# A change to a kernel

A Trainium2 kernel in raw Bass. Each change is traced through the code before it is run; then its result is given, and at the end why.

## The inputs

From the reference program:

~~~python
kernel_name = 'mk_decoder_postln_d1_seqx_r8_881c36'
~~~

The reference program's inputs, by name, type and shape:

~~~text
x: float32 [64, 128, 128]
ctx_768: float32 [64, 120, 96]
mask_BxS2_bf1: bool [64, 120]
L0_attn_Wq: float32 [128, 128]
L0_attn_Wk: float32 [128, 128]
L0_attn_Wv: float32 [128, 128]
L0_xattn_g_norm: float32 [128]
L0_xattn_null_kv: float32 [2, 64]
L0_xattn_Wq: float32 [128, 1024]
L0_xattn_Wkv: float32 [96, 2048]
L0_xattn_Wout: float32 [1024, 128]
L0_xattn_g_out: float32 [128]
L0_ffn_Wg: float32 [8, 128]
L0_ffn_W1: float32 [8, 128, 512]
L0_ffn_W2: float32 [8, 256, 128]
~~~

## The kernel

This version passes the check below. Parts that the changes do not touch are left out, as marked.

~~~python
from contextlib import ExitStack
import concourse.bass as bass
from concourse import mybir
F32 = mybir.dt.float32
F32R = mybir.dt.float32r
BF16 = mybir.dt.bfloat16
I32 = mybir.dt.int32
U8 = mybir.dt.uint8
ALU = mybir.AluOpType
ACT = mybir.ActivationFunctionType
AX_X = mybir.AxisListType.X
B, T, D = 64, 128, 128
S2, C = 120, 96
H, E = 16, 64
KEYS = S2 + 1
GB = 4
NG = B // GB
HH = H // 2
HB = HH // 2
HP = H // 2
# ... lines 21 to 26 left out
MASKED = -float(2 ** 100)
# ... lines 28 to 35 left out
class Chain:
# ... lines 37 to 44 left out
    def link(self, ins):
        ins.then_inc(self.sem, 1)
        self.n += 1
        if self.loop is None:
            self.eng.wait_ge(self.sem, self.n)
        else:
            i, start, per, _ = self.loop
            self.eng.wait_ge(self.sem, i * per + (self.n - start * per))
def wait(eng, sem, value):
    if not isinstance(value, int) or value > 0:
        eng.wait_ge(sem, value)
def decoder(nc, x, xT_in, ctxT_in, mask, wqT_s, wkT_s, wv_s, g_norm, null_kv, wq_c, wkv, wout, g_out, wgT_in, w1, w2, out):
    with ExitStack() as stack:
        def sb(name, shape, dt=F32):
            return stack.enter_context(nc.sbuf_tensor(name, shape, dt))
        def pair(name):
# ... lines 61 to 66 left out
        ps_s, ps_t, ps_v, ps_w = pair("ps_scores"), pair("ps_turned"), pair("ps_values"), pair("ps_work")
        W, F = 0, 1
        ident = sb("ident", [128, 128])
        causal = sb("causal", [T, T])
        before = sb("before", [128, 128], BF16)
# ... lines 72 to 82 left out
        wq_hi, wq_lo = sb("wq_hi", [D, H * E], F32R), sb("wq_lo", [D, H * E], F32R)
        wk_hi, wk_lo = sb("wk_hi", [C, H * E], F32R), sb("wk_lo", [C, H * E], F32R)
        wv_hi, wv_lo = sb("wv_hi", [C, H * E], F32R), sb("wv_lo", [C, H * E], F32R)
        wout_sb = sb("wout_sb", [128, H * E // 128, D])
# ... lines 87 to 103 left out
        mv1 = sb("mv1", [T, GB, 2])
        rs1, rn1 = sb("rs1", [T, GB]), sb("rn1", [T, 2, GB])
        lnt = sb("lnt", [T, 3, GB])
# ... lines 107 to 110 left out
        qT = sb("qT", [128, HP, GB, T])
        kT = sb("kT", [128, HP, GB, KEYS])
        V = [sb(f"V{i}", [KEYS, H, E]) for i in range(2)]
        top = sb("top", [T, 2, HB])
        shifted = [sb(f"shifted{i}", [T, 2, HB, KEYS]) for i in range(2)]
        P = [sb(f"P{i}", [T, H, KEYS]) for i in range(2)]
# ... lines 117 to 124 left out
        x2 = routed[:, 0, :, 0:D]
        x2T = sb("x2T", [D, GB, T])
        logits = sb("logits", [T, GB, X])
        m12 = sb("m12", [T, 2, GB])
        eq, L2 = sb("eq", [T, GB, X]), sb("L2", [T, GB, X])
        r12 = sb("r12", [T, 2, GB])
        oh = sb("oh", [T, 2, GB, X])
        picked = sb("picked", [T, GB, X], BF16)
        dlt, ex, gate = sb("dlt", [T, GB]), sb("ex", [T, GB]), sb("gate", [T, 2, GB])
        pos, taken = sb("pos", [T, GB, X]), sb("taken", [T, X])
        at = sb("at", [T, 2, GB, X])
        place, first, over = sb("place", [T, 2, GB]), sb("first", [T, 2, GB]), sb("over", [T, 2, GB])
        slot_f = sb("slot_f", [T, 2, GB])
# ... lines 138 to 144 stand in the diff
                       sA_done sV_done sS_done sPT_done sPV_done x1T_done x2T_done logits_done rank_done
                       shifted_done totals_done out_centred out_var r2_done
                       sS_masked r1_done r1_var x1_done x2_done picked_done rank_read slots_done dlt_done r2_var
                       probs_done probs_normed v_kept PT_kept a_kept OT_kept
                       sA_kept sV_kept sP_done sPT_kept x1T_kept x2T_kept logits_kept ex_done
                       out_rstd x1_rstd x1_norm x2_rstd x1_saved x1T_split ctxT_split
                       dve_chain pool_chain act_chain waited""".split():
            s[name] = sem(name)
        with ExitStack() as early:
            def eb(name, shape, dt=F32):
                return early.enter_context(nc.sbuf_tensor(name, shape, dt))
            wqT_a, wkT_a = eb("wqT_a", [D, D]), eb("wkT_a", [D, D])
            wq_f, wk_f, wv_f = eb("wq_f", [D, H * E]), eb("wk_f", [C, H * E]), eb("wv_f", [C, H * E])
# ... lines 158 to 177 left out
        rs3, nb3 = [sb(f"rs3_{i}", [T, GB]) for i in range(TRING)], [sb(f"nb3_{i}", [T, GB]) for i in range(TRING)]
        lne3 = [lnt[:, i, :] for i in range(2)]
        block = stack.enter_context(nc.Block())
        def live(g, k):
            if not isinstance(g, int):
                return True, True, True
            c = GB * g + k
            return c < B, 1 <= c <= B, 2 <= c < B + 2
        def more(g):
            return not isinstance(g, int) or g + 1 < NG
        def routes(g):
            return not isinstance(g, int) or 1 <= g <= NG
        def places(g):
# ... lines 191 to 196 stand in the diff
            group(1)
            with eng.Fori(2, NG - 1) as g:
                if chain:
                    chain.enter(g, 2, links)
                group(g)
            if chain:
                chain.leave(NG - 3)
            group(NG - 1)
            group(NG)
        def alone(eng):
            eng.sem_inc(s["waited"], 1)
        def scatter_count(t, par):
            return t * 32 + (64 - 32 * par)
        def heads4(ps, rows, width):
            return ps[:rows, :, 0:HB * width].rearrange("p b (h e) -> p b h e", h=HB)
        @block.sync
        def _(sp):
# ... lines 214 to 218 left out
            sp.dma_start(wk_f[:], wkv[:, 0:H * E]).then_inc(s["wk_in"], 16)
            sp.dma_start(g_col[:], g_norm.rearrange("(d o) -> d o", o=1)).then_inc(s["wq_in"], 16)
            sp.dma_start(wq_f[:], wq_c).then_inc(s["wq_in"], 16)
            sp.dma_start(x_raw[:], x[0:GB].rearrange("b t d -> t b d")).then_inc(s["x_in"], 16)
            for half in range(2):
                sp.dma_start(mask_u8[B * half:B * (half + 1), :], mask).then_inc(s["mask_in"], 16)
                sp.dma_start(null_k[E * half:E * (half + 1), :], null_kv[0].rearrange("(e o) -> e o", o=1)).then_inc(s["mask_in"], 16)
            sp.dma_start(wv_f[:], wkv[:, H * E:2 * H * E]).then_inc(s["wv_in"], 16)
            for i in range(2):
                sp.dma_start(V[i][S2:KEYS], null_kv[1:2, :].unsqueeze(1).broadcast_to([1, H, E])).then_inc(s["small_in"], 16)
            sp.dma_start(wgT[:], wgT_in).then_inc(s["small_in"], 16)
            sp.dma_start(g_out_bc[:], g_out.rearrange("(o d) -> o d", o=1).broadcast_to([T, D])).then_inc(s["small_in"], 16)
            sp.dma_start(wout_sb[:], wout.rearrange("(j p) d -> p j d", p=128)).then_inc(s["wout_in"], 16)
            def preset_slots():
                sp.wait_ge(s["unused_set"], 1)
# ... lines 234 to 239 left out
            def flat_of(dram, i):
                part = dram[i:i + 1] if isinstance(i, int) else dram[bass.ds(i, 1)]
# ... lines 242 to 245 left out
            def load_x(g):
                sp.wait_ge(s["r1_done"], g)
                part = x[g * GB:(g + 1) * GB] if isinstance(g, int) else x[bass.ds(g * GB, GB)]
                sp.dma_start(x_raw[:], part.rearrange("b t d -> t b d")).then_inc(s["x_in"], 16)
            def load_ctx(g):
                sp.wait_ge(s["ctxT_split"], g)
# ... lines 252 to 255 left out
            def group(g):
                ahead = not isinstance(g, int) or g + 2 < NG
                if isinstance(g, int) and g == 0:
                    preset_slots()
                if ahead:
                    load_xT(g + 2)
                if routes(g):
                    sp.wait_ge(s["x2_done"], g)
                    of = slice((g - 1) * GB, g * GB) if isinstance(g, int) else bass.ds((g - 1) * GB, GB)
                    sp.dma_start(ys_by_token[:, of, 0, :], x2).then_inc(s["x2_saved"], 16)
                if ahead:
# ... lines 267 to 270 left out
            sp.dma_start(w1_all[:], w1.rearrange("e d f -> d e f")).then_inc(s["ffn_in"], 16)
            sp.dma_start(w2_all[:], w2.rearrange("e (i p) d -> p e i d", p=128)).then_inc(s["ffn_in"], 16)
            group(1)
            preset_results(1)
            with sp.Fori(2, NG - 2) as g:
                group(g)
            group(NG - 2)
            group(NG - 1)
            group(NG)
            sp.wait_ge(s["scattered"], 16 * 2 * GB * NG)
            sp.wait_ge(s["xs_filled"], 16 * SLOTS // FILL_ROWS)
            def rows_of(dram, t):
                part = dram[t * SG:(t + 1) * SG] if isinstance(t, int) else dram[bass.ds(t * SG, SG)]
                return part.rearrange("(p r) d -> p r d", p=128)
            def expert_pair(i):
                for u in range(2 * GPX):
                    t = 2 * GPX * i + u
                    if not isinstance(t, int) or t >= RING:
# ... lines 289 to 293 left out
            def results_of(t):
                return ys_by_token[:, t * GB:(t + 1) * GB] if isinstance(t, int) else ys_by_token[:, bass.ds(t * GB, GB)]
            def tokens_of(dram, t):
                part = dram[t * GB * T:(t + 1) * GB * T] if isinstance(t, int) else dram[bass.ds(t * (GB * T), GB * T)]
# ... lines 298 to 304 left out
            def token_groups(i, more=True):
                for u in range(TRING):
                    t = TRING * i + u
                    if more:
                        sp.wait_ge(s["r3_summed"], t + 1)
                        load_y(t + TRING, u)
                    if not (isinstance(t, int) and t == 0):
# ... lines 312 to 317 left out
            with sp.Fori(1, NG // TRING - 1) as i:
                token_groups(i)
            token_groups(NG // TRING - 1, more=False)
            store(NG - 1, TRING - 1)
            for u in range(TRING):
                sp.wait_ge(s[f"out_saved{u}"], 16 * NG // TRING)
        @block.gpsimd
        def _(pool):
            chain = Chain(pool, s["pool_chain"])
            chain.link(pool.memset(ident[:], 0.0))
            pool.affine_select(out=ident[:], in_=ident[:], pattern=[[-1, 128]], compare_op=ALU.not_equal,
                               fill=1.0, base=0, channel_multiplier=1).then_inc(s["ident_set"], 1)
            pool.wait_ge(s["ident_set"], 1)
            def split_ctx(g):
                pool.wait_ge(s["ctx_in"], g * 16 + 16)
                alone(pool)
                pool.tensor_copy(ctxT_hi[:], ctxT[:]).then_inc(s["ctx_hi_set"], 1)
                pool.wait_ge(s["ctx_hi_set"], g + 1)
                alone(pool)
                pool.tensor_tensor(ctxT_lo[:], ctxT[:], ctxT_hi[:].bitcast(F32), ALU.subtract).then_inc(s["ctxT_split"], 1)
            def select(g):
                alone(pool)
# ... lines 340 to 347 stand in the diff
            for half in range(2):
                chain.link(pool.affine_select(out=ident_b[:], in_=ident_b[:], pattern=[[-1, B]], compare_op=ALU.not_equal,
                                              fill=1.0, base=-B * half, channel_multiplier=1))
            chain.link(pool.memset(zeros[:], 0.0))
            chain.link(pool.memset(unused[:], 0.0))
            pool.memset(taken[:], 0.0).then_inc(s["zero_set"], 1)
            split_ctx(0)
            select(0)
            for t in (before, ones_b):
                chain.link(pool.memset(t[:], 1.0))
            chain.link(pool.affine_select(out=before[:], in_=before[:], pattern=[[1, 128]], compare_op=ALU.is_gt,
                                          fill=0.0, base=0, channel_multiplier=-1))
            for e in range(X):
                chain.link(pool.memset(rev[:, e:e + 1], float(X - e)))
            for j in range(2):
                chain.link(pool.memset(routed[:, j, :, D + 2], float(1 - j)))
            pool.memset(top[:], 0.0).then_inc(s["consts"], 1)
            def rsqrt(dst, var, plus):
# ... lines 366 to 380 stand in the diff
            alone(pool)
            pool.tensor_tensor(wv_lo[:], wv_f[:], wv_hi[:].bitcast(F32), ALU.subtract).then_inc(s["wv_split"], 1)
            def norm_probs(m, par, half):
                pool.wait_ge(s["totals_done"], m)
                alone(pool)
                part = P[par][:, HH * half:HH * (half + 1), :]
                pool.tensor_tensor(part, part, rec[half][:].unsqueeze(2).broadcast_to([T, HH, KEYS]),
                                   ALU.mult).then_inc(s["probs_normed"], 1)
            def scatter(b):
                for j in range(2):
                    pool.indirect_dma_start(
                        out=xs_d, out_offset=bass.IndirectOffsetOnAxis(ap=slot[:, j, b:b + 1], axis=0),
                        in_=routed[:, j, b, :], in_offset=None, bounds_check=SLOTS - 1,
                        oob_is_err=False).then_inc(s["scattered"], 16)
            def group(g):
                for k in range(GB):
                    c, p, q = live(g, k)
                    cnt = 2 * GB * g + 2 * k
# ... lines 399 to 429 stand in the diff
                        pool.tensor_copy(x1_late[:], x1[:, 1:GB, :]).then_inc(s["x1_saved"], 1)
                    if k == 3 and routes(g):
                        pool.wait_ge(s["x2_done"], g)
                        alone(pool)
                        chain.link(pool.tensor_copy(routed[:, 1, :, 0:D], x2))
            all_groups(pool, group, chain, POOL_LINKS)
            pool.wait_ge(s["slots_done"], NG)
            for b in range(GB):
                scatter(b)
            pool.wait_ge(s["ys_filled"], 16 * TOKENS // FILL_ROWS)
            pool.wait_ge(s["x2_saved"], 16 * NG)
            def expert_pair(i):
# ... lines 442 to 453 left out
            def token_groups(i):
                for u in range(TRING):
                    t = TRING * i + u
                    pool.wait_ge(s["r3_var"], t + 1)
                    if not isinstance(t, int) or t >= TRING:
                        pool.wait_ge(s["out_ready"], t - (TRING - 1))
                    rsqrt(rs3[u][:], mv3[u][:, :, 1], lne3[u % 2]).then_inc(s["r3_rstd"], 1)
            token_groups(0)
            with pool.Fori(1, NG // TRING) as i:
                chain.enter(i, 1, TRING)
                token_groups(i)
            chain.leave(NG // TRING - 1)
        @block.scalar
        def _(act):
            def copy(dst, src, **kw):
                return nc.scalar.activation(dst, src, ACT.Copy, **kw)
            def self_AV(g):
                act.wait_ge(s["sA_done"], g + 1)
                copy(sA[:].rearrange("p b t -> p (b t)"), ps_w[:, F, :]).then_inc(s["sA_kept"], 1)
                act.wait_ge(s["sV_done"], g + 1)
                copy(sV[:].rearrange("p b t -> p (b t)"), ps_w[:, W, :]).then_inc(s["sV_kept"], 1)
            def self_exp(g):
                act.wait_ge(s["sS_masked"], g + 1)
                for b in range(GB):
                    last = nc.scalar.activation(sP[:, b, :], sS[:, b, :], ACT.Exp, bias=s_nmax[:, b:b + 1],
                                                accum_out=s_sum[:, b:b + 1])
                last.then_inc(s["sP_done"], 1)
            def self_PT(g):
                act.wait_ge(s["sPT_done"], g + 1)
                copy(sPT[:].rearrange("p b t -> p (b t)"), ps_w[:, F, :]).then_inc(s["sPT_kept"], 1)
# ... lines 484 to 490 stand in the diff
                        copy(kT[:, i, :, 0:S2], bank(i)[:, 0:GB * S2].rearrange("p (b j) -> p b j", b=GB)).then_inc(s["a_kept"], 1)
                    else:
                        copy(qT[:, i - HP].rearrange("p b t -> p (b t)"), bank(i)).then_inc(s["a_kept"], 1)
            act.wait_ge(s["wk_in"], 16)
            copy(wk_hi[:], wk_f[:]).then_inc(s["wk_his"], 1)
            self_AV(0)
# ... lines 497 to 505 stand in the diff
                                     shifted[half][:].rearrange("p b h j -> p (b h j)"), ACT.Exp,
                                     scale=(rn1[:, 0, k:k + 1])).then_inc(s["probs_done"], 1)
            def keep_PT(cnt, half):
                act.wait_ge(s["PT_done"], cnt + (half - 1))
                copy(PT[:].rearrange("p h t -> p (h t)"), ps_t[:KEYS].rearrange("p b n -> p (b n)")).then_inc(s["PT_kept"], 1)
            def keep_OT(cnt, half):
                act.wait_ge(s["pv_done"], cnt + (half - 1))
                copy(OT[:, HB * half:HB * (half + 1), :].rearrange("p j t -> p (j t)"), ps_v[:, half, :]).then_inc(s["OT_kept"], 1)
            def group(g):
                for k in range(GB):
                    c, p, q = live(g, k)
                    cnt = 2 * GB * g + 2 * k
                    if k == 0 and c:
                        act.wait_ge(s["x1_norm"], g + 1)
                        if p:
# ... lines 521 to 535 stand in the diff
                        self_exp(g + 1)
                    if p:
                        keep_PT(cnt, 1)
                    if k == 0 and more(g):
                        self_AV(g + 1)
                    if k == 1 and more(g):
                        self_PT(g + 1)
                    if k == 2 and routes(g):
                        act.wait_ge(s["x2T_done"], g)
                        copy(x2T[:].rearrange("p b t -> p (b t)"), ps_w[:, W, :]).then_inc(s["x2T_kept"], 1)
                    if k == 3 and more(g):
                        turn_x1(g + 1)
                    if k == 3 and more(g):
                        keep_kq(g + 1, range(0, 4))
                    if c and not (k == 3 and more(g)):
                        exp_half(cnt, k, 1)
                    if p:
                        keep_OT(cnt, 1)
                    if k == 3 and more(g):
                        keep_kq(g + 1, range(4, 7))
                        exp_half(cnt, k, 1)
                    if k == 3 and more(g):
                        keep_kq(g + 1, range(7, H))
# ... lines 559 to 562 left out
            def rows_hi(t):
                act.wait_ge(s["xgT_done"], t + 1)
                copy(xgT_hi[:], ps_t[:, 0, :]).then_inc(s["xg_hi_kept"], 1)
            def weights_hi(e, par):
                one = slice(e, e + 1) if isinstance(e, int) else bass.ds(e, 1)
                copy(w2_e[par][:], w2_all[:, one].rearrange("p o i d -> p (o i) d"))
                copy(w1_hi[par][:], w1_all[:, one].rearrange("p o f -> p (o f)")).then_inc(s["w1_hi_kept"], 1)
            def expert_pair(i):
                for u in range(2 * GPX):
                    t = 2 * GPX * i + u
                    act.wait_ge(s["inp_done"], t + 1)
                    if not isinstance(t, int) or t >= 1:
                        act.wait_ge(s["hid_done"], t)
                    nc.scalar.activation(act_u, ps_v[:], ACT.Gelu).then_inc(s["gelu_done"], 1)
                    if not (isinstance(t, int) and t + 1 == X * GPX):
                        rows_hi(t + 1)
                    e = 2 * i + (u // GPX + 1)
                    if u % GPX == 1 and not (isinstance(e, int) and e == X):
                        weights_hi(e, (u // GPX + 1) % 2)
            act.wait_ge(s["ffn_in"], 16 * 2)
# ... lines 583 to 588 left out
            def token_groups(i):
                for u in range(TRING):
                    t = TRING * i + u
                    act.wait_ge(s["nb_set"], t + 1)
                    if not isinstance(t, int) or t >= TRING:
# ... lines 594 to 599 left out
            with act.Fori(1, NG // TRING) as i:
                token_groups(i)
        @block.vector
        def _(dve):
            chain = Chain(dve, s["dve_chain"])
            v = nc.vector
            dve.wait_ge(s["zero_set"], 1)
            v.tensor_scalar(unused[:, :, D:D + 1].bitcast(I32), unused[:, :, D:D + 1], 1.0, float(SKIP), ALU.mult,
                            ALU.add).then_inc(s["unused_set"], 1)
            dve.wait_ge(s["setup_qk"], 1)
            v.tensor_scalar(wqk[:], ps_s[:, 1, 0:D], float(D) ** -0.5, None, ALU.mult).then_inc(s["setup_done"], 1)
            dve.wait_ge(s["wk_his"], 1)
            v.tensor_tensor(wk_lo[:], wk_f[:], wk_hi[:].bitcast(F32), ALU.subtract).then_inc(s["wk_split"], 1)
            dve.wait_ge(s["wq_in"], 16 * 2)
            v.tensor_scalar(wq_f[:], wq_f[:], g_col[:, 0:1], float(E) ** -0.5, ALU.mult, ALU.mult).then_inc(s["wq_scaled"], 1)
            def self_mask(g):
                dve.wait_ge(s["sS_done"], g + 1)
                chain.link(v.tensor_tensor(sS[:], ps_w[:, F, :].rearrange("p (b t) -> p b t", b=GB),
                                           causal[:].unsqueeze(1).broadcast_to([T, GB, T]), ALU.add))
                v.tensor_reduce(s_nmax[:], sS[:], AX_X, ALU.max, negate=True).then_inc(s["sS_masked"], 1)
            def self_residual(g):
# ... lines 621 to 623 left out
                for b in range(GB):
                    last = v.scalar_tensor_tensor(r1[:, b, :], ps_w[:, F, T * b:T * (b + 1)], s_rec[:, b:b + 1],
                                                  x_raw[:, b, :], ALU.mult, ALU.add)
                last.then_inc(s["r1_done"], 1)
            def self_stats(g):
                dve.wait_ge(s["r1_done"], g + 1)
                for b in range(GB):
                    last = v.bn_stats(st6[:, b, :], r1[:, b, :])
                chain.link(last)
                alone(dve)
                for b in range(GB):
                    last = v.bn_aggr(mv1[:, b, :], st6[:, b, :])
                last.then_inc(s["r1_var"], 1)
            def x1T_rest(g):
                dve.wait_ge(s["x1T_kept"], g + 1)
                v.tensor_tensor(x1T_lo[:].rearrange("p b t -> p (b t)"), ps_w[:, F, :],
                                x1T_hi[:].rearrange("p b t -> p (b t)").bitcast(F32), ALU.subtract).then_inc(s["x1T_split"], 1)
            def self_apply(g):
                dve.wait_ge(s["x1_rstd"], g + 1)
                for b in range(GB):
# ... lines 644 to 650 stand in the diff
            dve.wait_ge(s["mask_in"], 16 * 4)
            chain.link(v.tensor_copy(mask_f[:], mask_u8[:]))
            v.tensor_scalar(mask_b[:, 0:S2], mask_f[:], 1.0, -MASKED, ALU.subtract, ALU.mult).then_inc(s["mask_set"], 1)
            v.tensor_copy(kT[:, :, :, S2:KEYS], null_k[:].unsqueeze(1).unsqueeze(1).broadcast_to([128, HP, GB, 1])).then_inc(s["null_set"], 1)
            self_residual(0)
# ... lines 656 to 661 stand in the diff
                    last = v.tensor_scalar(result_row[:, j, b:b + 1], ps_s[:, 0, 0:1], float(K2 * B), float(K2 * b + j),
                                           ALU.mult, ALU.add)
            last.then_inc(s["rows_set"], 1)
            dve.wait_ge(s["rows_set"], 1)
            def shift(c, cnt, half, p):
                dve.wait_ge(s["scores_done"], cnt + (half + 1))
                scores = heads4(ps_s, T, KEYS)
                chain.link(v.tensor_reduce(top[:], scores, AX_X, ALU.max))
                if p:
                    dve.wait_ge(s["probs_done"], cnt + (half - 1))
                v.tensor_tensor(shifted[half][:], scores, top[:].unsqueeze(3).broadcast_to([T, 2, HB, KEYS]),
                                ALU.subtract).then_inc(s["shifted_done"], 1)
            def sum_probs(m, par, half):
# ... lines 675 to 679 left out
            def route_top2(g):
                dve.wait_ge(s["logits_kept"], g)
                revs = rev[:].unsqueeze(1).broadcast_to([T, GB, X])
                for j in range(2):
# ... lines 684 to 689 left out
                    if j == 0:
                        chain.link(v.scalar_tensor_tensor(L2[:], oh[:, 0], MASKED, logits[:], ALU.mult, ALU.add))
                v.tensor_tensor(picked[:], oh[:, 0], oh[:, 1], ALU.add).then_inc(s["picked_done"], 1)
                v.tensor_tensor(dlt[:], m12[:, 1, :], m12[:, 0, :], ALU.subtract).then_inc(s["dlt_done"], 1)
            def route_ranks(g):
                dve.wait_ge(s["rank_done"], g)
                ranks = ps_w[:, F, 0:(GB + 1) * X].rearrange("p (b e) -> p b e", e=X)
                chain.link(v.tensor_tensor(pos[:], ranks[:, 0:GB, :], taken[:].unsqueeze(1).broadcast_to([T, GB, X]), ALU.add))
                v.tensor_tensor(taken[:], taken[:], ranks[:, GB, :], ALU.add).then_inc(s["rank_read"], 1)
            def route_slots(g):
# ... lines 700 to 706 left out
                v.tensor_scalar(first[:], r12[:], -float(CAP), float(X * CAP), ALU.mult, ALU.add)
                chain.link(v.tensor_scalar(over[:], place[:], float(CAP), None, ALU.is_ge))
                chain.link(v.tensor_tensor(slot_f[:], first[:], place[:], ALU.add))
                v.tensor_scalar(routed[:, :, :, D + 1], gate[:], 1.0, None, ALU.mult)
                v.tensor_scalar(routed[:, :, :, D].bitcast(I32), result_row[:], 1.0, None, ALU.mult)
                v.scalar_tensor_tensor(slot[:], over[:], float(SKIP), slot_f[:], ALU.mult, ALU.add).then_inc(s["slots_done"], 1)
                dve.wait_ge(s["slots_done"], g)
                chain.link(v.tensor_scalar(result_row[:], result_row[:], float(K2 * GB), None, ALU.add))
            def group(g):
                for k in range(GB):
                    c, p, q = live(g, k)
                    cnt = 2 * GB * g + 2 * k
                    if p:
                        sum_probs(cnt, (k + 1) % 2, 1)
                    if k == 3 and more(g):
                        self_stats(g + 1)
                    if c:
                        shift(c, cnt, 0, p)
                    if k == 2 and routes(g):
                        dve.wait_ge(s["x2_rstd"], g)
                        if not isinstance(g, int) or g >= 2:
# ... lines 728 to 733 left out
                    if q:
                        dve.wait_ge(s["wout_done"], GB * g + (k - 1))
                        chain.link(v.bn_stats(st_o[:], ps_w[:, W, 0:D]))
# ... lines 737 to 739 left out
                        v.scalar_tensor_tensor(centred[:], ps_w[:, W, 0:D], mv_o[:, 0:1], g_out_bc[:], ALU.subtract,
                                               ALU.mult).then_inc(s["out_centred"], 1)
                    if k == 3 and more(g):
                        dve.wait_ge(s["x1_saved"], g + 1)
                        self_apply(g + 1)
                    if k == 1 and more(g):
                        self_mask(g + 1)
                    if k == 0 and places(g):
                        route_ranks(g - 1)
                    if c:
                        sum_probs(cnt + 1, k % 2, 0)
                    if k == 3 and more(g):
# ... lines 752 to 769 left out
                    if c:
                        shift(c, cnt, 1, p)
                    if k == 0 and places(g):
                        route_slots(g - 1)
                    if k == 2 and more(g):
# ... lines 775 to 780 left out
            route_ranks(NG)
            route_slots(NG)
            def rows_lo(t):
                dve.wait_ge(s["xg_hi_kept"], t + 1)
                v.tensor_tensor(xgT_lo[:], ps_t[:, 0, :], xgT_hi[:].bitcast(F32), ALU.subtract).then_inc(s["xg_lo_kept"], 1)
            def weights_lo(e, par):
                dve.wait_ge(s["w1_hi_kept"], e + 1)
                alone(dve)
                one = slice(e, e + 1) if isinstance(e, int) else bass.ds(e, 1)
                v.tensor_tensor(w1_lo[par][:], w1_all[:, one].rearrange("p o f -> p (o f)"), w1_hi[par][:].bitcast(F32),
                                ALU.subtract).then_inc(s["w_split"], 1)
            def keep_y(t, u):
                dve.wait_ge(s["y_done"], t + 1)
                if not isinstance(t, int) or t >= 2:
# ... lines 795 to 801 left out
            def expert_pair(i):
                for u in range(2 * GPX):
# ... lines 804 to 806 left out
                    v.tensor_tensor(hid[u % 2], act_u, ps_w[:], ALU.mult).then_inc(s["hid_done"], 1)
                    if not (isinstance(t, int) and t + 1 == X * GPX):
                        rows_lo(t + 1)
                    e = 2 * i + (u // GPX + 1)
                    if u % GPX == 1 and not (isinstance(e, int) and e == X):
                        weights_lo(e, (u // GPX + 1) % 2)
                    if not isinstance(t, int) or t >= 1:
# ... lines 814 to 826 left out
            def token_groups(i):
                for u in range(TRING):
                    t = TRING * i + u
                    dve.wait_ge(s[f"y_back{u}"], i * 16 + 16)
                    if not isinstance(t, int) or t >= TRING:
# ... lines 832 to 841 left out
                    if not isinstance(t, int) or t >= 1:
                        minus_mean(t - 1, (u - 1) % TRING)
            token_groups(0)
            with dve.Fori(1, NG // TRING) as i:
                chain.enter(i, 1, TRING)
                token_groups(i)
            chain.leave(NG // TRING - 1)
            minus_mean(NG - 1, TRING - 1)
        @block.tensor
        def _(pe):
# ... lines 852 to 859 left out
            def self_AV(g):
                pe.wait_ge(s["xT_in"], g * 16 + 16)
                mm(ps_w[:, F, :], wqk[:], xT[:].rearrange("p b t -> p (b t)"), start=True, stop=True).then_inc(s["sA_done"], 1)
                for b in range(GB):
                    last = mm(ps_w[:, W, T * b:T * (b + 1)], xT[:, b, :], wv_self[:], start=True, stop=True)
                last.then_inc(s["sV_done"], 1)
            def self_S(g):
                pe.wait_ge(s["sA_kept"], g + 1)
                for b in range(GB):
                    last = mm(ps_w[:, F, T * b:T * (b + 1)], sA[:, b, :], xT[:, b, :], start=True, stop=True)
                last.then_inc(s["sS_done"], 1)
            def self_PT(g):
                pe.wait_ge(s["sS_masked"], g + 1)
                pe.wait_ge(s["sP_done"], g + 1)
                for b in range(GB):
                    last = turn(ps_w[:, F, T * b:T * (b + 1)], sP[:, b, :])
                last.then_inc(s["sPT_done"], 1)
            def self_PV(g):
                pe.wait_ge(s["sPT_kept"], g + 1)
                pe.wait_ge(s["sV_kept"], g + 1)
                for b in range(GB):
                    last = mm(ps_w[:, F, T * b:T * (b + 1)], sPT[:, b, :], sV[:, b, :], start=True, stop=True)
                last.then_inc(s["sPV_done"], 1)
            def turn_x1(g):
                pe.wait_ge(s["x1_done"], g + 1)
# ... lines 885 to 894 stand in the diff
                            (ctxT_hi[:].rearrange("p b j -> p (b j)"),
                             ctxT_lo[:].rearrange("p b j -> p (b j)"))).then_inc(s["a_done"], 1)
                    else:
                        at = slice(2 * E * (i - HP), 2 * E * (i - HP + 1))
                        mm3(bank(i), (wq_hi[:, at], wq_lo[:, at]),
                            (x1T_hi[:].rearrange("p b t -> p (b t)"),
                             x1T_lo[:].rearrange("p b t -> p (b t)"))).then_inc(s["a_done"], 1)
            pe.wait_ge(s["self_in"], 16 * 3)
            mm(ps_s[:, 1, 0:D], wqT_a[:], wkT_a[:], start=True, stop=True).then_inc(s["setup_qk"], 1)
# ... lines 904 to 921 stand in the diff
                       mask_b[E * b:E * (b + 1), :].unsqueeze(1).broadcast_to([E, HB, KEYS]), start=True, stop=False)
            def score(k, half, i):
                for b in range(2):
                    last = mm(ps_s[:, b, KEYS * i:KEYS * (i + 1)], qT[E * b:E * (b + 1), HB * half + i, k, :],
                              kT[E * b:E * (b + 1), HB * half + i, k, :], start=False, stop=(i == HB - 1))
                if i == HB - 1:
                    last.then_inc(s["scores_done"], 1)
            def turn_probs(par, half):
                for i in range(HH):
                    last = turn(ps_t[:KEYS, i // HB, T * (i % HB):T * (i % HB + 1)], P[par][:, HH * half + i, :])
                last.then_inc(s["PT_done"], 1)
            def weigh(par, half, first, end):
                for i in range(first, end):
                    last = mm(ps_v[E * (i % 2):E * (i % 2 + 1), half, T * (i // 2):T * (i // 2 + 1)],
                              V[par][:, HH * half + i, :], PT[:, HB * (i % 2) + i // 2, :], start=True, stop=True)
                if end == HH:
                    last.then_inc(s["pv_done"], 1)
            def rank(g):
                pe.wait_ge(s["picked_done"], g)
                pe.wait_ge(s["logits_kept"], g)
                ranks = ps_w[:, F, 0:(GB + 1) * X]
# ... lines 943 to 945 left out
                                  start=(a == 0), stop=(a == min(b, GB - 1)))
                last.then_inc(s["rank_done"], 1)
            def group(g):
                for k in range(GB):
                    c, p, q = live(g, k)
                    cnt = 2 * GB * g + 2 * k
                    done = GB * g + k
                    if p:
                        pe.wait_ge(s["probs_normed"], cnt - 1)
                        wait(pe, s["PT_kept"], cnt - 2)
                        if k == 0 and c:
                            pe.wait_ge(s["a_kept"], g * H + (H - 2))
# ... lines 958 to 964 stand in the diff
                        for i in range(HB):
                            score(k, 0, i)
                    if k == 0 and places(g):
                        rank(g - 1)
                    if k == 3 and routes(g):
                        pe.wait_ge(s["x2T_kept"], g)
                        if more(g):
                            pe.wait_ge(s["r1_done"], g + 2)
                        elif places(g):
                            pe.wait_ge(s["rank_read"], g - 1)
                        for b in range(GB):
                            last = mm(ps_w[:, F, X * b:X * (b + 1)], x2T[:, b, :], wgT[:], start=True, stop=True)
# ... lines 977 to 982 stand in the diff
                                       (wv_hi[:, BANK * j:BANK * (j + 1)], wv_lo[:, BANK * j:BANK * (j + 1)]))
                        last.then_inc(s["v_done"], 1)
                    if k == 1 and more(g):
                        pe.wait_ge(s["sV_kept"], g + 2)
                    if q:
                        wait(pe, s["out_centred"], done - 2)
                        for j in range(8):
                            last = mm(ps_w[:, W, 0:D], OT[:, j, :], wout_sb[:, j, :], start=(j == 0), stop=(j == 7))
                        last.then_inc(s["wout_done"], 1)
                    if k == 1 and more(g):
                        self_S(g + 1)
                    if k == 2 and more(g):
                        self_PV(g + 1)
                    if p:
                        if c:
                            pe.wait_ge(s["v_kept"], done + 1)
                        pe.wait_ge(s["PT_kept"], cnt - 1)
                        weigh((k + 1) % 2, 0, 0, HH)
# ... lines 1001 to 1006 stand in the diff
                            score(k, 1, i)
                        if k == 3 and more(g):
                            if routes(g):
                                pe.wait_ge(s["logits_kept"], g)
                            turn_x1(g + 1)
                    if k == 0 and more(g):
                        if q:
                            pe.wait_ge(s["out_centred"], done - 1)
                        if places(g):
                            pe.wait_ge(s["rank_read"], g - 1)
                        self_AV(g + 1)
                    if k == 1 and more(g):
                        self_PT(g + 1)
                    if k == 2 and routes(g):
# ... lines 1021 to 1023 left out
                        for b in range(GB):
                            last = turn(ps_w[:, W, T * b:T * (b + 1)], x2[:, b, :])
                        last.then_inc(s["x2T_done"], 1)
                    if p:
                        pe.wait_ge(s["PT_kept"], cnt)
                        weigh((k + 1) % 2, 1, 0, HB)
                        if k == 3 and more(g):
                            pe.wait_ge(s["ctxT_split"], g + 2)
                            project(g + 1, range(0, 2))
                        weigh((k + 1) % 2, 1, HB, HH)
                    if k == 3 and more(g):
# ... lines 1035 to 1037 left out
                        project(g + 1, range(2, H))
                    if isinstance(g, int) and g == NG and k == 3:
                        rank(g)
            pe.wait_ge(s["wv_split"], 2)
            pe.wait_ge(s["rows_set"], 1)
            pe.wait_ge(s["mask_set"], 1)
            pe.wait_ge(s["null_set"], 1)
            pe.wait_ge(s["small_in"], 16 * 4)
            pe.wait_ge(s["wout_in"], 16)
# ... lines 1047 to 1049 left out
            def turn_rows(i, u):
                t = 2 * GPX * i + u
                pe.wait_ge(s[f"xg_in{u % RING}"], load_count(i, u))
                if not isinstance(t, int) or t >= 1:
                    pe.wait_ge(s["xg_lo_kept"], t)
                for r in range(4):
                    last = turn(ps_t[:, 0, 128 * r:128 * (r + 1)], xg[u % RING][:, r, 0:D])
                last.then_inc(s["xgT_done"], 1)
            def up(t, u):
                e = u // GPX
                pe.wait_ge(s["xg_lo_kept"], t + 1)
                if not isinstance(t, int) or t >= 1:
                    pe.wait_ge(s["hid_done"], t)
                for b in range(4):
                    ps = ps_v if b < 2 else ps_w
# ... lines 1065 to 1069 left out
            def down(t, u):
                e = u // GPX
                pe.wait_ge(s["hid_done"], t + 1)
                if not isinstance(t, int) or t >= 2:
# ... lines 1074 to 1079 left out
            def expert_pair(i):
                for u in range(2 * GPX):
# ... lines 1082 to 1085 left out
                    if not (isinstance(t, int) and t + 1 == X * GPX):
                        turn_rows(i + (u + 1) // (2 * GPX), (u + 1) % (2 * GPX))
                    if not isinstance(t, int) or t >= 1:
# ... lines 1089 to 1097 left out
def kernel(**inputs):
# ... lines 1099 to 1103 left out
    laid = {
        "x": given["x"],
        "xT": given["x"].reshape(NG, GB, T, D).transpose(0, 3, 1, 2).reshape(NG, D, GB * T),
        "ctxT": given["ctx_768"].reshape(NG, GB, S2, C).transpose(0, 3, 1, 2).reshape(NG, C, GB * S2),
# ... lines 1108 to 1131 left out
~~~

## The check

Each version is built for the chip and then run in the instruction-level simulator with its race detector on. The run must end, and the outputs must be finite and agree with the reference within bounds. A version can fail by a data race, a semaphore race, a deadlock, NaN or inf, wrong values, a read of memory that it has not written, or a refusal by the build. The simulator fills memory that was never written with NaN and refuses most reads of bytes that still belong to an earlier tile.

## Change 1, to the kernel above

~~~diff
--- before.py
+++ after.py
@@ -138,7 +138,7 @@
         slot = sb("slot", [T, 2, GB], I32)
         result_row = sb("result_row", [T, 2, GB])
         s = {}
-        for name in """self_in small_in wq_in wk_in wv_in wout_in ffn_in mask_in ident_set unused_set rows_set token_no zero_set consts setup_qk setup_done
+        for name in """self_in small_in causal_set wq_in wk_in wv_in wout_in ffn_in mask_in ident_set unused_set rows_set token_no zero_set consts setup_qk setup_done
                        mask_set mask_lower null_set wq_scaled wq_his wq_split wk_his wk_split wv_split ctx_hi_set sel_set
                        x_in xT_in ctx_in xs_filled ys_filled x2_saved scattered
                        scores_done v_done PT_done a_done pv_done wout_done
@@ -191,6 +191,9 @@
             return not isinstance(g, int) or g >= 2
         def bank(slot):
             pair = ps_t if slot % 4 < 2 else ps_w
+            return pair[:, slot % 2, :]
+        def first_bank(slot):
+            pair = (ps_t, ps_v, ps_t, ps_v, ps_t, ps_v, ps_w, ps_t)[slot // 2]
             return pair[:, slot % 2, :]
         def all_groups(eng, group, chain=None, links=0):
             group(0)
@@ -340,8 +343,8 @@
                 of = ident_b[:, g * GB:(g + 1) * GB] if isinstance(g, int) else ident_b[:, bass.ds(g * GB, GB)]
                 pool.tensor_copy(sel[:], of.unsqueeze(2).broadcast_to([128, GB, T])).then_inc(s["sel_set"], 1)
             chain.link(pool.memset(causal[:], 0.0))
-            chain.link(pool.affine_select(out=causal[:], in_=causal[:], pattern=[[-1, T]], compare_op=ALU.is_ge,
-                                          fill=MASKED, base=0, channel_multiplier=1))
+            pool.affine_select(out=causal[:], in_=causal[:], pattern=[[-1, T]], compare_op=ALU.is_ge,
+                               fill=MASKED, base=0, channel_multiplier=1).then_inc(s["causal_set"], 1)
             chain.link(pool.memset(neg_half[:], -0.5))
             chain.link(pool.memset(mask_b[:], 0.0))
             chain.link(pool.memset(ident_b[:], 0.0))
@@ -366,15 +369,17 @@
                 alone(pool)
                 chain.link(pool.tensor_scalar(plus, var, EPS, None, ALU.add))
                 return pool.tensor_tensor(dst, plus, neg_half[:, 0:dst.shape[1]], ALU.pow)
-            def self_norm(g):
+            def self_rstd(g):
                 pool.wait_ge(s["r1_var"], g + 1)
+                rsqrt(rs1[:], mv1[:, :, 1], lnt[:, 0, :]).then_inc(s["x1_rstd"], 1)
+            def self_scale(g):
                 var = mv1[:, :, 1]
-                rsqrt(rs1[:], var, lnt[:, 0, :]).then_inc(s["x1_rstd"], 1)
                 pool.wait_ge(s["x1_rstd"], g + 1)
                 chain.link(pool.tensor_tensor(lnt[:, 1, :], rs1[:], rs1[:], ALU.mult))
                 chain.link(pool.tensor_tensor(lnt[:, 2, :], lnt[:, 1, :], var, ALU.mult))
                 rsqrt(rn1[:, 1, :], lnt[:, 2, :], lnt[:, 0, :]).then_inc(s["x1_norm"], 1)
-            self_norm(0)
+            self_rstd(0)
+            self_scale(0)
             pool.wait_ge(s["wv_in"], 16)
             pool.tensor_copy(wv_hi[:], wv_f[:]).then_inc(s["wv_split"], 1)
             pool.wait_ge(s["wv_split"], 1)
@@ -399,31 +404,33 @@
                     if p:
                         norm_probs(cnt, (k + 1) % 2, 1)
                     if k == 3 and more(g):
-                        self_norm(g + 1)
+                        self_rstd(g + 1)
+                        pool.wait_ge(s["v_done"], GB * g + GB)
+                        split_ctx(g + 1)
                     if q:
                         pool.wait_ge(s["out_var"], GB * g + (k - 1))
                         rsqrt(rs_o[:], mv_o[:, 1:2], lne_o[:]).then_inc(s["out_rstd"], 1)
-                    if k == 3 and more(g):
-                        pool.wait_ge(s["v_done"], GB * g + GB)
-                        split_ctx(g + 1)
+                    if k == 1 and places(g):
+                        scatter(1)
                     if c:
                         norm_probs(cnt + 1, k % 2, 0)
                     if k == 3 and more(g):
                         pool.wait_ge(s["scores_done"], 2 * GB * (g + 1))
                         select(g + 1)
+                        self_scale(g + 1)
                     if k == 0 and places(g):
                         pool.wait_ge(s["slots_done"], g - 1)
                         pool.wait_ge(s["xs_filled"], 16 * SLOTS // FILL_ROWS)
                         alone(pool)
-                        for b in range(GB // 2):
-                            scatter(b)
+                        scatter(0)
                     if k == 1 and places(g):
-                        for b in range(GB // 2, GB):
-                            scatter(b)
+                        scatter(2)
                     if k == 1 and routes(g):
                         pool.wait_ge(s["r2_var"], g)
                         rsqrt(rs2[:], mv2[:, :, 1], lne2[:]).then_inc(s["x2_rstd"], 1)
-                    if k == 1 and (not isinstance(g, int) or g < NG):
+                    if k == 1 and places(g):
+                        scatter(3)
+                    if k == 2 and (not isinstance(g, int) or g < NG):
                         if routes(g):
                             pool.wait_ge(s["r2_done"], GB * g)
                         alone(pool)
@@ -484,7 +491,7 @@
             def turn_x1(g):
                 act.wait_ge(s["x1T_done"], g + 1)
                 copy(x1T_hi[:].rearrange("p b t -> p (b t)"), ps_w[:, F, :]).then_inc(s["x1T_kept"], 1)
-            def keep_kq(g, parts):
+            def keep_kq(g, parts, bank=bank):
                 for i in parts:
                     act.wait_ge(s["a_done"], g * H + (i + 1))
                     if i < HP:
@@ -497,9 +504,11 @@
             act.wait_ge(s["wq_scaled"], 1)
             copy(wq_hi[:], wq_f[:]).then_inc(s["wq_his"], 1)
             self_exp(0)
+            keep_kq(0, range(0, 3), first_bank)
             self_PT(0)
+            keep_kq(0, range(3, HP), first_bank)
             turn_x1(0)
-            keep_kq(0, range(H))
+            keep_kq(0, range(HP, HP + HB), first_bank)
             def exp_half(cnt, k, half):
                 act.wait_ge(s["shifted_done"], cnt + (half + 1))
                 nc.scalar.activation(P[k % 2][:, HH * half:HH * (half + 1), :].rearrange("p h j -> p (h j)"),
@@ -521,15 +530,21 @@
                             act.wait_ge(s["probs_done"], cnt)
                         copy(rn1[:, 0, :], rn1[:, 1, :]).then_inc(s["act_chain"], 1)
                         act.wait_ge(s["act_chain"], g + 1)
+                        if isinstance(g, int) and g == 0:
+                            keep_kq(0, range(HP + HB, H), first_bank)
                     if k == 3 and routes(g):
                         act.wait_ge(s["logits_done"], g)
                         copy(logits[:].rearrange("p b e -> p (b e)"), ps_w[:, F, 0:GB * X]).then_inc(s["logits_kept"], 1)
                     if p:
                         keep_PT(cnt, 0)
                     if c:
+                        ahead = isinstance(g, int) and g == 0 and k == 0
+                        if ahead:
+                            exp_half(cnt, k, 0)
                         act.wait_ge(s["v_done"], GB * g + (k + 1))
                         copy(V[k % 2][:S2], ps_v[:S2].rearrange("p b (h e) -> p (b h) e", e=E)).then_inc(s["v_kept"], 1)
-                        exp_half(cnt, k, 0)
+                        if not ahead:
+                            exp_half(cnt, k, 0)
                     if p:
                         keep_OT(cnt, 0)
                     if k == 1 and more(g):
@@ -644,7 +659,7 @@
                     last = v.tensor_scalar(x1[:, b, :], r1[:, b, :], mv1[:, b, 0:1], rs1[:, b:b + 1],
                                            ALU.subtract, ALU.mult)
                 last.then_inc(s["x1_done"], 1)
-            dve.wait_ge(s["consts"], 1)
+            dve.wait_ge(s["causal_set"], 1)
             self_mask(0)
             dve.wait_ge(s["wq_his"], 1)
             v.tensor_tensor(wq_lo[:], wq_f[:], wq_hi[:].bitcast(F32), ALU.subtract).then_inc(s["wq_split"], 1)
@@ -656,6 +671,7 @@
             self_stats(0)
             self_apply(0)
             x1T_rest(0)
+            dve.wait_ge(s["consts"], 1)
             dve.wait_ge(s["token_no"], 1)
             for b in range(GB):
                 for j in range(2):
@@ -885,10 +901,10 @@
                 for b in range(GB):
                     last = turn(ps_w[:, F, T * b:T * (b + 1)], x1[:, b, :])
                 last.then_inc(s["x1T_done"], 1)
-            def project(g, parts):
+            def project(g, parts, bank=bank):
                 for i in parts:
-                    if i >= 4:
-                        pe.wait_ge(s["a_kept"], g * H + (i - 3))
+                    if i >= 4 and not (bank is first_bank and i in (12, 13)):
+                        pe.wait_ge(s["a_kept"], g * H + (i - 3 if bank is not first_bank or i < 12 else i - 5))
                     if i < HP:
                         at = slice(2 * E * i, 2 * E * (i + 1))
                         mm3(bank(i)[:, 0:GB * S2], (wk_hi[:, at], wk_lo[:, at]),
@@ -904,18 +920,20 @@
             pe.wait_ge(s["setup_done"], 1)
             self_AV(0)
             self_S(0)
+            pe.wait_ge(s["ctxT_split"], 1)
+            pe.wait_ge(s["wk_split"], 1)
+            project(0, range(0, 3), first_bank)
             pe.wait_ge(s["ident_set"], 1)
             self_PT(0)
+            project(0, range(3, 4), first_bank)
             self_PV(0)
             pe.wait_ge(s["consts"], 1)
             mm(ps_s[:, 0, 0:1], before[:], ones_b[:, 0:1], start=True, stop=True).then_inc(s["token_no"], 1)
-            pe.wait_ge(s["ctxT_split"], 1)
-            pe.wait_ge(s["wk_split"], 1)
-            project(0, range(0, 2))
+            project(0, range(4, HP), first_bank)
             turn_x1(0)
             pe.wait_ge(s["wq_split"], 1)
             pe.wait_ge(s["x1T_split"], 1)
-            project(0, range(2, H))
+            project(0, range(HP, HP + HB), first_bank)
             def mask_scores(k):
                 for b in range(2):
                     mm(ps_s[:, b, 0:HB * KEYS].rearrange("p (i j) -> p i j", i=HB), sel[E * b:E * (b + 1), k, :],
@@ -958,7 +976,8 @@
                         turn_probs((k + 1) % 2, 0)
                     if c:
                         if k == 0:
-                            pe.wait_ge(s["a_kept"], g * H + H)
+                            first = isinstance(g, int) and g == 0
+                            pe.wait_ge(s["a_kept"], HP + HB if first else g * H + H)
                             pe.wait_ge(s["sel_set"], g + 1)
                         wait(pe, s["shifted_done"], cnt)
                         mask_scores(k)
@@ -977,6 +996,8 @@
                         last.then_inc(s["logits_done"], 1)
                     if p or q:
                         wait(pe, s["OT_kept"], cnt - 2)
+                    if k == 0 and isinstance(g, int) and g == 0:
+                        project(0, range(HP + HB, H), first_bank)
                     if c:
                         for j in range(2):
                             last = mm3(ps_v[:S2, j, :], (ctxT_hi[:, k, :], ctxT_lo[:, k, :]),
@@ -1001,6 +1022,8 @@
                         pe.wait_ge(s["probs_normed"], cnt)
                         turn_probs((k + 1) % 2, 1)
                     if c:
+                        if k == 0 and isinstance(g, int) and g == 0:
+                            pe.wait_ge(s["a_kept"], H)
                         pe.wait_ge(s["shifted_done"], cnt + 1)
                         mask_scores(k)
                         for i in range(HB):
~~~

### Trace

1. The hunks, in order.
 - `causal_set` joins the semaphores.
 - `first_bank(slot)` maps slot pairs 0..7 to ps_t, ps_v, ps_t, ps_v, ps_t, ps_v, ps_w, ps_t.
 - The causal `affine_select` leaves the chain and increments `causal_set`.
 - `self_norm` splits into `self_rstd` and `self_scale`.
 - Pool's group moves `split_ctx(g + 1)` ahead of the `out_rstd` work and `self_scale` behind `select`. It spreads the four scatters and moves the `x1_late` copy from k=1 to k=2.
 - ACT's `keep_kq` takes a bank function. Group 0's keeps are 0..2, 3..7, 8..11, then 12..15 inside group 0. At g=0, k=0, `exp_half` precedes the V copy.
 - DVE waits for `causal_set` before `self_mask(0)`, and for `consts` only after `x1T_rest(0)`.
 - PE's `project` gets new waits and is interleaved. Group 0 starts on `a_kept` 12, projects 12..15 after half 0's scores, and waits for 16 before half 1.

2. Are group 0's PSUM slots reused safely? Slots 0,1 are in ps_t; 2,3 ps_v; 4,5 ps_t; 6,7 ps_v; 8,9 ps_t; 10,11 ps_v; 12,13 ps_w; 14,15 ps_t. For i=4..11 the wait is `a_kept >= i - 3`: i=4 waits for 1 (slot 0 kept), and i=11 waits for 8 (slot 7). That is the previous holder of the same bank each time. For i=14 the wait is 9 (slot 8, ps_t bank 0), and for i=15 it is 10 (slot 9). All match.

3. Slots 12 and 13 have no wait. Who last used ps_w? Bank W held `self_AV(0)`'s values, read by ACT under `sV_kept`, on which PE waits in `self_PV(0)`. Bank F last held `turn_x1(0)`, read by ACT and then by DVE's `x1T_rest`. PE waits for `x1T_split` before slots 8..11, and that DVE subtraction itself followed `x1T_kept`. Both banks are free.

4. What follows slots 12..15? The V matmuls write both banks of ps_v, last held by slots 10 and 11. `a_kept` >= `HP + HB` = 12 was passed before the scores, so they are kept. `self_AV(1)` writes ps_w at the end of k=0, and `turn_probs` writes ps_t at k=1. Both follow `pe.wait_ge(s["a_kept"], H)`, value 16.

5. Do the scores read finished operands? Half 0 reads kT 0..3 and qT 0..3, which are slots 0..3 and 8..11: 12 keeps in order. Half 1 reads kT 4..7 and qT 4..7, slots up to 15, behind 16. The null key column stays behind `null_set`.

6. Does the interleaving deadlock? ACT runs self_exp, keeps 0..2, self_PT, keeps 3..7, turn_x1, keeps 8..11. PE runs self_S, projects 0..2, self_PT, project 3, self_PV, projects 4..7, turn_x1, projects 8..11. `sP_done` needs `sS_masked`, which needs `sS_done`, and this precedes project 0. `sPT_done` needs no keep. Project 4 needs keep 0, which comes before ACT's self_PT. Each wait points backward.
 In group 0 ACT waits for `x1_norm` 1 (`self_scale(0)`, before Pool's groups), then for `a_done` 13..16. PE produces these after half 0's scores, for which it waits inside the group for 12 keeps and `sel_set` only. ACT's exp then needs `shifted_done` 1 from those scores, and V comes after it. PE's wait for 16 is met by keeps that precede exp. There is no cycle.

7. The default `bank=bank` binds the outer function at definition, so `bank is first_bank` is false for later groups and their wait stays `i - 3`. PE's new local `first` is assigned and read under the same k == 0 branch. The operands are the same shapes: each pair supplies a 512-column bank, and 480 columns are used for keys.

8. DVE's `consts` wait moved past the `mask_b` write. Can Pool's `memset(mask_b)` race with it, since it follows `causal_set`? DVE began with `dve.wait_ge(s["zero_set"], 1)`. That is raised by `memset(taken)`, issued after the chain wait for the `mask_b` memset had passed. The order exists. `causal` itself is awaited under its own name, and its memset was linked before the select. `top`, `rev` and the routed constants are touched after the moved `consts` wait. PE keeps its own `consts` wait before the token matmul, and `rows_set` still guards ps_s bank 0.

9. Chain arithmetic: removing one link before the loops lowers `n` by one on both the increments and the waits. Within a group the links are only rearranged: one in `self_rstd`, three in `self_scale`, the same four as before. `POOL_LINKS` still fits. The body of `enter` is left out.

10. `self_scale` later: `rs1` and `mv1` must survive. DVE writes `mv1` again only at k=3 of the next group. By then ACT has waited for `x1_norm` and its exps feed DVE's sums. `lnt[:, 0]` is rewritten only after `x1_rstd` is awaited. ACT's rn1 copy waits for `x1_norm` g+1, produced behind `scores_done` 2·GB·g of the earlier group, which does not need ACT's next group.

11. `split_ctx` ahead of `out_rstd` at k=3: does v_done 4g+4 need that rstd? PE's V matmul at k=3 waits for `probs_normed` cnt-1, `PT_kept` cnt-2, `shifted_done` cnt, `x2T_kept` g, `r1_done` g+2 and `OT_kept` cnt-2. All come from k<=2 or earlier. PE's `out_centred` wait comes after V. `ctx_in` comes from SP, whose printed waits ahead of its context loads are `unused_set`, `x2_done`, `r1_done` and `ctxT_split` of earlier stages; its exact load line in the group is left out. No cycle shows.

12. Scatters: tokens 0, 1, 2, 3 are issued once each, the last at k=1, before DVE's x2 overwrite at k=2. Its wait there is in left-out lines, but the total of 8 increments of 16 is the same. `scatter(3)` sits after the rsqrt, which needs only `r2_var`, already waited on at k=1.

13. The `x1_late` copy at k=2: `r2_done` 4g covers its old tokens, the last consumed at k=1. DVE overwrites x1 at k=3 after `x1_saved` g+1, which is raised at k=2 in time. In the last group no such wait is printed. Pool's k=3 `out_rstd` still comes after the copy in its queue, and the reader of token 4g+1 would need that rstd. The reading line is left out, so this keeps some doubt.

14. `exp_half` before V at g=0, k=0 reads `rn1[:, 0]` after `act_chain` and writes P[0], which is unused before.

15. No fault follows from the printed lines. The riskiest new access is PE's unguarded write of slots 12 and 13 into ps_w, closed by `x1T_split` and `sV_kept`. Next is the early `mask_b` write, closed by `zero_set`. The remaining doubt is in the unseen `x1_late` reader and the unseen SP load order. The forecast is that the version passes.

Verdict before the run: it passes the check (chance of passing: 85 in 100).

### Result

The version failed with a data race.

~~~text
PsumBankConflict: PSUM bank conflict (core 0): PE WRITE(ps_values) and the earlier Activation READ(ps_values) both use PSUM bank 4, partitions 0-31, and nothing orders them: the earlier instruction is Activation instruction #29 and engine PE is only synchronized with Activation instructions through #28.
Prior Instruction I-1467 : ACT Activation wait:S[v_done]>=1 out=[dt.float32@V0_set:[[1024, 120], [1, 1024]]] in=[dt.float32@ps_values_set:[[1024, 120], [1, 1024]], 0, 1, 0] func=ActivationFunctionType.Copy  update:S[v_kept]++1
Current Instruction I-4175 :  PE Matmult out=[dt.float32@ps_values_set:[[1024, 120], [1, 512]]] in=[dt.float32r@wv_hi_set:[[1024, 96], [1, 512]], dt.float32r@ctxT_hi_set+120:[[480, 96], [1, 120]]] start_tensor_calc=True stop_tensor_calc=False tile_size=(128, 128) tile_position=(0, 0) 
~~~

## Trying a fix

The message pairs ACT's copy of `ps_v` into `V[0]` (wait `v_done` >= 1, ACT #29) with PE's V matmul on `ctxT_hi` offset 120, token k=1 of group 0. PE's ACT knowledge ends at #28. Before that matmul, PE waits for `probs_normed` 1, which follows `totals_done` and `probs_done` 1. Formerly `exp_half` stood behind the V copy, so this chain covered the read. The `ahead` branch puts it in front. `OT_kept` is awaited at 0, hence skipped; `shifted_done` 2 needs only scores; the `v_kept` wait comes after the matmul. A repair can make PE wait for `v_kept` 1 before that write. Placing it there keeps the early exp. Only token 0 is reordered; later tokens still copy V before their exp.

~~~diff
--- before.py
+++ after.py
@@ -999,4 +999,6 @@
                     if k == 0 and isinstance(g, int) and g == 0:
                         project(0, range(HP + HB, H), first_bank)
+                    if k == 1 and isinstance(g, int) and g == 0:
+                        pe.wait_ge(s["v_kept"], 1)
                     if c:
                         for j in range(2):
~~~

The wait orders both matmul halves at k=1 after the reported ACT read. It cannot close a cycle: that copy needs `v_done` 1 and an exp fed by half 0's scores, all issued by PE at k=0. The next `v_kept` increment follows `v_done` 2, hence the new wait, so the count is safe. A second fault could still hide in the `x1_late` move or other left-out lines, but the printed orders hold, so a pass is likely. Chance of passing: 86 in 100.

The patched version passed the check.

The run confirms that waiting for `v_kept` 1 closes the reported order, and the check reports no second fault; the patched version was not run on a chip. It cures the fault and keeps the early exp; no other printed place needs it. "`shifted_done` 2 needs only scores" is too narrow: DVE first issues `sum_probs(cnt + 1, k % 2, 0)`. That `totals_done` follows `probs_done` 1 was a guess at left-out lines.

## Why change 1 failed

Before the change the V copy stood ahead of the exp in ACT's queue, so PE's wait on a result of that exp covered the copy too. The Trainium skill's PSUM page gives the rule: a PE write and an ACT read of one bank and quadrant need a semaphore between them. The order is missing on a chip too; whether timing produces an overlap was not run.

The trace in hindsight. Step 14 is true as written but stopped short: "`exp_half` before V at g=0, k=0 reads `rn1[:, 0]` after `act_chain` and writes P[0], which is unused before." It checked the moved instruction's operands and assumed that nobody relied on the old order of the two. Listing PE's waits before the k=1 V matmuls, `probs_normed` `cnt - 1`, `PT_kept` `cnt - 2`, `shifted_done` `cnt` and `OT_kept` `cnt - 2` with cnt=2, would have shown that none of them waits on the copy itself, and that what they reach on ACT is the exp, which the copy now follows.

Step 4 stopped at the k=0 writer of `ps_v` and never asked who reads it before k=1 writes. Step 6 even noted "V comes after it", but used it only to exclude a cycle.

Step 15's "No fault follows from the printed lines" was false. It named `ps_w` slots 12 and 13 as the riskiest access; their ordering holds, and the risk lay in `ps_v`.

To carry over. When two instructions on one in-order engine swap places, list the waits elsewhere on the one that was later, direct or through other engines. Each may have covered the other's reads and writes implicitly, in SBUF as in PSUM, so check the next conflicting access to those bytes or, in PSUM, to that bank and quadrant.
